# A change to a kernel

A Trainium2 kernel in raw Bass. Each change is traced through the code before it is run; then its result is given, and at the end why.

## The inputs

From the reference program:

~~~python
kernel_name = 'mk_seq_preln_d2_jaxref_r8_b7c2e4'
~~~

The reference program's inputs, by name, type and shape:

~~~text
L0_attn_x: float32 [8, 1024, 128]
L0_attn_Wq: float32 [256, 128]
L0_attn_Wkv_down: float32 [64, 128]
L0_attn_Wk_up: float32 [256, 64]
L0_attn_Wv_up: float32 [256, 64]
L0_attn_Wo: float32 [128, 256]
L0_ffn_gate_w: float32 [14, 128]
L0_ffn_w1: float32 [14, 128, 256]
L0_ffn_b1: float32 [14, 256]
L0_ffn_w2: float32 [14, 256, 128]
L0_ffn_b2: float32 [14, 128]
L1_attn_Wq: float32 [128, 128]
L1_attn_Wk: float32 [128, 128]
L1_attn_Wv: float32 [128, 128]
L1_attn_Wo: float32 [128, 128]
L1_ffn_router_w: float32 [8, 128]
L1_ffn_W1: float32 [8, 128, 512]
L1_ffn_b1: float32 [8, 512]
L1_ffn_W2: float32 [8, 512, 128]
L1_ffn_b2: float32 [8, 128]
~~~

## The kernel

This version passes the check below. Parts that the changes do not touch are left out, as marked.

~~~python
from contextlib import ExitStack
import concourse.bass as bass
from concourse import mybir
F32 = mybir.dt.float32
BF16 = mybir.dt.bfloat16
F16 = mybir.dt.float16
I32 = mybir.dt.int32
U32 = mybir.dt.uint32
ALU = mybir.AluOpType
ACT = mybir.ActivationFunctionType
AX = mybir.AxisListType
P = 128
B, T, D = 8, 1024, 128
NTOK = B * T
TILES = NTOK // P
G = 4
GT = G * P
GROUPS = TILES // G
H0, DH0, LR = 8, 32, 64
HW0 = H0 * DH0
UNITS = B * H0
KT = T // P
# ... lines 23 to 28 left out
E0, F0 = 14, 256
E1, F1 = 8, 512
BT = 256
REGION = NTOK + BT
LN_EPS = 1e-5
# ... lines 34 to 43 left out
def apart(eng, sem, value, passed):
    eng.wait_ge(sem, value)
    eng.sem_inc(passed, 1)
# ... lines 47 to 50 left out
    def sem(name):
        held.append(nc.alloc_semaphore(f"{prefix}_{name}", num=next(ids)))
        return held[-1]
# ... lines 54 to 57 left out
        sem = semaphores(ctx, nc, "c", True)
# ... lines 59 to 78 left out
        def sb(name, shape, dt=F32):
            return ctx.enter_context(nc.sbuf_tensor(name, shape, dt))
        sem = semaphores(ctx, nc, "pj", False)
        wq, wd = sb("wq", [P, HW0]), sb("wd", [P, LR])
        wku, wvu = sb("wku", [LR, HW0]), sb("wvu", [LR, HW0])
        stats, mv, rstd = sb("pj_stats", [P, G, 6]), sb("pj_mv", [P, G, 2]), sb("pj_rstd", [P, G])
        shift = sb("pj_shift", [P, G])
        xn = sb("pj_xn", [P, G, D])
        xT = sb("pj_xT", [P, GT])
# ... lines 88 to 92 left out
        p_xT = ctx.enter_context(nc.psum_tensor("pj_pxT", [P, GT], F32))
# ... lines 94 to 105 left out
        def after(g, n=1):
            return g[0] + (g[1] + n) // 2, (g[1] + n) % 2
        def number(g):
            return g[0] * 2 + g[1]
        def exists(g):
            return not isinstance(number(g), int) or 0 <= number(g) < GROUPS
        def from_first(eng, sem, value):
            if not (isinstance(value, int) and value <= 0):
                eng.wait_ge(sem, value)
        def groups(eng, iteration, first=-2):
            for g in range(first, 2):
                iteration((g // 2, g % 2))
            with eng.Fori(0, B - 3) as r:
                for i in range(2):
                    iteration((r + 1, i))
            for g in range(GROUPS - 4, GROUPS):
                iteration((g // 2, g % 2))
# ... lines 123 to 126 left out
            def load(g):
                sp.dma_start(x_of(g), x_v[:, bass.ds(number(g), 1)].rearrange("p o t d -> p (o t) d")).then_inc(x_arrived[g[1]], 16)
# ... lines 129 to 156 left out
            def turn(g):
                n = number(g)
                pe.wait_ge(xn_d, n + 1)
                from_first(pe, xT_d, n)
                for t in range(G):
                    mm = nc.tensor.transpose(p_xT[:, t * P:(t + 1) * P], xn[:, t, :], c["ident"][:, :])
                mm.then_inc(pxT_d, 1)
# ... lines 164 to 188 left out
            nc.tensor.matmul(norms[:, 0:HW0 + LR], c["ones"][:, :], squares[:, 0:HW0 + LR], start=True, stop=True)
            nc.tensor.matmul(norms[:, 512:512 + HW0], c["ones"][0:LR, :], squares[0:LR, HW0 + LR:2 * HW0 + LR],
                             start=True, stop=True).then_inc(norms_d, 1)
# ... lines 192 to 202 left out
            def normalise(g):
                n = number(g)
                apart(act, rstd_d, 2 * n + 2, passed)
                from_first(act, pxT_d, n)
                for t in range(G):
                    last = nc.scalar.activation(xn[:, t, :], x_of(g)[:, t, :], ACT.Identity,
                                                bias=shift[:, t:t + 1], scale=rstd[:, t:t + 1])
                last.then_inc(xn_d, 1)
# ... lines 211 to 277 left out
                def step(ins):
                    n[0] += 1
                    ins.then_inc(bounds_d, 1)
                    dve.wait_ge(bounds_d, n[0])
# ... lines 282 to 322 left out
def attend(nc, c, q2, k2, v0, o0, inv0, W0, w, ESCALE, wo, wg, oT):
    with ExitStack() as ctx:
        def sb(name, shape, dt=F32):
            return ctx.enter_context(nc.sbuf_tensor(name, shape, dt))
        sem = semaphores(ctx, nc, "at", True)
# ... lines 328 to 342 left out
        p_o = [ctx.enter_context(nc.psum_tensor(f"p_o{i}", [P, 2, Q], F32)) for i in range(2)]
# ... lines 344 to 350 left out
            sem(f"{n}") for n in ("ones", "max_scores", "max_read", "max_row", "max_T",
                                     "max_parts", "max_hi_d", "max_in", "scores", "probs", "pv",
                                     "sum_p", "den", "od", "inv", "o", "passed"))
# ... lines 354 to 356 left out
        def after(r, s, n=1):
            return r + (s + n) // SLOTS, (s + n) % SLOTS
        def before(r, s, n=1):
            return (r, s - n) if s >= n else (r - 1, s - n + SLOTS)
        def exists(r, s, n=0):
            r, s = after(r, s, n)
            return not isinstance(r, int) or r <= LAST
# ... lines 364 to 459 left out
            def normalise(r, s):
                u = r * SLOTS + s
                pool.wait_ge(inv_in[s % 2], ONE + (r * (SLOTS // 2) + s // 2 + 1) * 16)
                pool.wait_ge(o_out[s % 2], ONE + (r * (SLOTS // 2) + s // 2) * 16)
                nc.gpsimd.tensor_tensor(ot[s % 2][:, :], od[s][:, 0, :], inv[s % 2][:, :], ALU.mult).then_inc(o_d, 1)
# ... lines 465 to 519 left out
            nc.tensor.matmul(turn_bank(s)[0:KT, 0:P], rowmax[:, :], c["ident"][:, :], start=True, stop=True,
                             tile_position=(0, 0)).then_inc(max_T, 1)
# ... lines 522 to 547 left out
        def denominators(pe, r, s):
# ... lines 549 to 551 left out
            for k in range(len(POOL_SUMS) + 1, KT):
                last = spread(pe, s, 1, c["ones"][:, 0:DH0], probs[k], False, k == KT - 1,
# ... lines 554 to 592 left out
        def _(act):
# ... lines 594 to 598 left out
            def head(r, s):
                u = r * SLOTS + s
                for k in range(KT):
# ... lines 602 to 608 left out
                    for h in range(2):
                        act.wait_ge(scores, u * SCORES + 2 * k + h + 1)
                        nc.scalar.activation(probs[k][:, h * HALF:(h + 1) * HALF], score_bank(s, k, h)[:, :], ACT.Exp,
                                             scale=ESCALE[:, 0:1]).then_inc(probs_d, 1)
# ... lines 613 to 639 left out
        def _(dve):
# ... lines 641 to 672 left out
            nc.vector.reciprocal(inv[end][:, :], p_o[end][:, 1, :]).then_inc(last_inv, 1)
# ... lines 674 to 676 left out
def block_table(nc, dve, c, count, experts, blocks, tabs, done, n0):
    n = [n0]
    def step(ins):
        ins.then_inc(done, 1)
        n[0] += 1
        dve.wait_ge(done, n[0])
    R = NTOK // BT
    region = tabs["region"]
    step(nc.vector.tensor_scalar(region[:, :], c["iota"][:, 0:experts], float(REGION), None, ALU.mult))
# ... lines 686 to 689 left out
    step(nc.vector.tensor_scalar(cmp[:, 0:R], c["iota"][:, 0:R], float(BT), None, ALU.mult))
# ... lines 691 to 696 left out
    shape = [P, blocks, experts]
    step(nc.vector.tensor_tensor(je, c["iota"][:, 0:blocks].unsqueeze(2).broadcast_to(shape),
                                 upto[:, :].unsqueeze(1).broadcast_to(shape), ALU.is_ge))
    step(nc.vector.tensor_reduce(past[:, :], je, AX.X, ALU.add))
    step(nc.vector.tensor_tensor(je, je, used[:, :].unsqueeze(1).broadcast_to(shape), ALU.mult))
    step(nc.vector.tensor_reduce(first[:, :], je, AX.X, ALU.add))
    step(nc.vector.tensor_tensor(first[:, :], c["iota"][:, 0:blocks], first[:, :], ALU.subtract))
    step(nc.vector.tensor_scalar(first[:, :], first[:, :], float(BT), None, ALU.mult))
    step(nc.vector.tensor_scalar(live[:, :], past[:, :], float(REGION), None, ALU.mult))
    step(nc.vector.tensor_tensor(tabs["row"][:, :], first[:, :], live[:, :], ALU.add))
    step(nc.vector.tensor_scalar(tabs["expert"][:, :], past[:, :], float(experts - 1), None, ALU.min))
def find_rows(nc, dve, tabs, experts, SLOT, done):
    def step(n, ins):
        ins.then_inc(done, 1)
        dve.wait_ge(done, n)
    region, used, upto = tabs["region"], tabs["used"], tabs["upto"]
    slotf, over, jump = tabs["slotf"], tabs["over"], tabs["jump"]
    shape = [P, slotf.shape[1], experts - 1]
    step(1, nc.vector.tensor_tensor(upto[:, :], upto[:, :], used[:, :], ALU.subtract))
# ... lines 716 to 728 stand in the diff
    wide = {"cmp": 128, "region": experts, "used": experts, "upto": experts, "zero": experts, "past": blocks, "first": blocks,
            "ge": max(blocks, NTOK // BT) * experts, "live": blocks, "jump": experts - 1, "slotf": slots,
            "moved": slots}
    tabs = {n: ctx.enter_context(nc.sbuf_tensor(f"{name}_{n}", [P, w], F32)) for n, w in wide.items()}
    tabs["over"] = ctx.enter_context(nc.sbuf_tensor(f"{name}_over", [P, slots, experts - 1], F32))
    for n, w in (("row", blocks), ("expert", blocks), ("tail", experts)):
        tabs[n] = ctx.enter_context(nc.sbuf_tensor(f"{name}_{n}", [P, w], I32))
    return tabs
def zero_surplus(eng, xs, zeros, experts, surplus, out):
    for n in range(surplus):
        rows = slice(experts * REGION + n * BT, experts * REGION + (n + 1) * BT)
        eng.dma_start(xs[rows, :].rearrange("(p t) d -> p t d", p=P), zeros(n)).then_inc(out, 16)
def zero_tails(eng, xs, zeros, tabs, which, experts, out):
    for e in which:
        row = eng.value_load(tabs["tail"][0:1, e:e + 1], min_val=0, max_val=experts * REGION - BT)
        eng.dma_start(xs[bass.ds(row, BT), :].rearrange("(p t) d -> p t d", p=P), zeros(e)).then_inc(out, 16)
def route2(nc, c, X, XN, GATE, SLOT, tabs, o0, xs, wo, wg, oT):
    with ExitStack() as ctx:
        def sb(name, shape, dt=F32):
            return ctx.enter_context(nc.sbuf_tensor(f"r2_{name}", shape, dt))
# ... lines 749 to 814 stand in the diff
            sp.wait_ge(surplus_out, surplus_of(2, E0) * 16)
# ... lines 816 to 1019 stand in the diff
            return ctx.enter_context(nc.sbuf_tensor(f"{name}_{n}", shape, dt))
        sem = semaphores(ctx, nc, name, odd)
        def ps(n, shape):
            return ctx.enter_context(nc.psum_tensor(f"{name}_{n}", shape, F32))
        AHEAD = 4
        NF, NT = F // P, BT // P
        W = row_width(F)
        wb = [sb(f"w{i}", [P, W + D]) for i in range(AHEAD)]
        w1, b1 = [t[:, 0:F] for t in wb], [t[:, F:F + NF] for t in wb]
        w2 = [t[:, F + NF:W].rearrange("p (f d) -> p f d", f=NF) for t in wb]
        b2 = [t[:, W:W + D] for t in wb]
        xb = [sb(f"xb{i}", [P, NT, D + named * (D + 1)]) for i in range(AHEAD)]
        row_of = [sb(f"row_of{i}", [P, NT], I32) for i in range(AHEAD)]
        y = [sb(f"y{i}", [P, NT, D]) for i in range(AHEAD)]
        xT = [sb(f"xT{i}", [P, BT]) for i in range(2)]
        h = [sb(f"h{i}", [P, NF, BT]) for i in range(2)]
        p_xT = [ps(f"p_xT{i}", [P, 512]) for i in range(2)]
        p_h = [ps(f"p_h{i}", [P, max(NF, 2), BT]) for i in range(2)]
        p_y = [ps(f"p_y{i}", [P, 512]) for i in range(2)]
        rows_in = [sem(f"rows_in{i}") for i in range(AHEAD)]
        y_out = [sem(f"y_out{i}") for i in range(AHEAD)]
        pxT_d, xT_d, ph_d, h_d, py_d, plus_d, y_d, sent, taken, passed = (
            sem(n) for n in ("pxT", "xT", "ph", "h", "py", "plus", "y", "sent", "taken", "passed"))
# ... lines 1043 to 1045 left out
        def turn(pe, j, s, q):
            pe.wait_ge(rows_in[s], (q + 1) * 16)
            for t in range(NT):
                mm = nc.tensor.transpose(p_xT[s % 2][:, t * P:(t + 1) * P], xb[s][:, t, 0:D], c["ident"][:, :])
            mm.then_inc(pxT_d, 1)
        def hidden(pe, j, s, q):
            pe.wait_ge(taken, j + 1)
            pe.wait_ge(xT_d, j + 1)
            for f in range(NF):
                mm = nc.tensor.matmul(p_h[s % 2][:, f, :], w1[s][:, f * P:(f + 1) * P], xT[s % 2][:, :], start=True, stop=True)
            mm.then_inc(ph_d, 1)
        def outputs(pe, j, s, q):
            pe.wait_ge(h_d, j + 1)
            pe.wait_ge(y_d, Y0 + j - 1)
            for t in range(NT):
                for f in range(NF):
                    mm = nc.tensor.matmul(p_y[s % 2][:, t * P:(t + 1) * P], h[s % 2][:, f, t * P:(t + 1) * P], w2[s][:, f, :],
                                          start=(f == 0), stop=(f == NF - 1))
            mm.then_inc(py_d, 1)
        def copy_turned(dve, j, s, q):
            dve.wait_ge(pxT_d, j + 1)
            dve.wait_ge(ph_d, PH0 + j - 1)
            nc.vector.tensor_copy(xT[s % 2][:, :], p_xT[s % 2][:, 0:BT]).then_inc(xT_d, 1)
        def activate(act, j, s, q):
            act.wait_ge(ph_d, PH0 + j + 1)
            act.wait_ge(py_d, PY0 + j - 1)
            for f in range(NF):
                last = nc.scalar.activation(h[s % 2][:, f, :], p_h[s % 2][:, f, :], act_fn, bias=b1[s][:, f:f + 1])
            last.then_inc(h_d, 1)
        def add_bias(dve, j, s, q):
            apart(dve, sent, SENT0 + j - AHEAD + 1, passed)
            out_of = p_y[s % 2][:, 0:BT].rearrange("p (t d) -> p t d", t=NT)
            if named:
# ... lines 1079 to 1081 left out
                nc.vector.tensor_tensor(y[s][:, :, :], xb[s][:, :, D + 1:2 * D + 1],
                                        b2[s].unsqueeze(1).broadcast_to([P, NT, D]), ALU.add).then_inc(plus_d, 1)
                apart(dve, py_d, PY0 + j + 1, passed)
                dve.wait_ge(plus_d, j + 1)
                nc.vector.tensor_tensor(y[s][:, :, :], out_of, y[s][:, :, :], ALU.add).then_inc(y_d, 1)
            else:
                dve.wait_ge(py_d, PY0 + j + 1)
                nc.vector.tensor_tensor(y[s][:, :, :], out_of, b2[s].unsqueeze(1).broadcast_to([P, NT, D]), ALU.add).then_inc(y_d, 1)
        def load(sp, j, s, q):
            row = sp.value_load(tabs["row"][0:1, bass.ds(j, 1)], min_val=0, max_val=E * REGION + surplus * BT - BT)
            sp.dma_start(xb[s][:, :, :], xs[bass.ds(row, BT), :].rearrange("(p t) d -> p t d", p=P)).then_inc(rows_in[s], 16)
# ... lines 1093 to 1112 left out
            def step(r, k):
                for offset, part in parts:
                    m = k + offset
                    part(eng, r * AHEAD + m, m % AHEAD, r + m // AHEAD)
# ... lines 1117 to 1182 left out
def linear(nc, c, X, XN, GATE, SLOT, BESTP, HOT, W1, w, ys):
    with ExitStack() as ctx:
        def sb(name, shape, dt=F32):
            return ctx.enter_context(nc.sbuf_tensor(f"ln_{name}", shape, dt))
        sem = semaphores(ctx, nc, "ln", False)
        def ps(name, shape):
            return ctx.enter_context(nc.psum_tensor(f"ln_{name}", shape, F32))
        wqkv, wo, wr = sb("wqkv", [P, 3 * D]), sb("wo", [P, D]), sb("wr", [P, E1])
        slot = [sb(f"slot{i}", [P, G * 2], I32) for i in range(2)]
        rows = [sb(f"rows{i}", [P, G * 2, D]) for i in range(2)]
        moe = sb("moe", [P, G, D])
        stats, mv, rstd, shift, xn, xT = ({k: sb(f"{n}_{k}", shape) for k in "ac"} for n, shape in (
            ("stats", [P, G, 6]), ("mv", [P, G, 2]), ("rstd", [P, G]), ("shift", [P, G]), ("xn", [P, G, D]), ("xT", [P, GT])))
# ... lines 1196 to 1203 left out
        o, oT = sb("o", [P, G, D]), sb("oT", [P, GT])
        top, total = sb("top", [P, G]), sb("total", [P, G])
        shifted, prob, rank = (sb(n, [P, G, E1]) for n in ("shifted", "prob", "rank"))
# ... lines 1207 to 1210 left out
        p_prev, p_st, p_y = ps("p_prev", [P, 512]), ps("p_st", [P, 512]), ps("p_y", [P, G, D])
        S = {n: sem(n) for n in (
            "w_in", "ones", "mask", "x_a", "x_c", "stats_a", "stats_c", "root_a", "root_c",
            "rstd_a", "rstd_c", "xn_a", "xn_c", "pxT_a", "pxT_c", "xT_a", "xT_c", "qkv", "qk", "v", "pqT", "qT",
            "kc", "kv", "st", "raw", "state", "cum", "prev", "prod", "o", "poT", "oT", "y", "kept", "logits", "shift",
            "exp", "passed", "w1_in", "moe", "clip", "den", "num", "sum", "eps", "slots", "gated", "top", "router")}
        rows_in = [sem(f"rows_in{i}") for i in range(2)]
        passed = S["passed"]
        block = ctx.enter_context(nc.Block())
        def after(g, n=1):
            return g[0] + (g[1] + n) // 2, (g[1] + n) % 2
        def number(g):
            return g[0] * 2 + g[1]
        def exists(g):
            return not isinstance(number(g), int) or 0 <= number(g) < GROUPS
        def from_first(eng, name, value):
            if not (isinstance(value, int) and value <= 0):
                eng.wait_ge(S[name], value)
# ... lines 1229 to 1234 left out
        def groups(eng, iteration):
            for g in range(-2, 2):
                iteration((g // 2, g % 2))
            with eng.Fori(0, B - 2) as r:
                for i in range(2):
                    iteration((r + 1, i))
            for g in range(GROUPS - 2, GROUPS + 2):
                iteration((g // 2, g % 2))
        def group_of(T_, g, width=D):
            return T_[:, bass.ds(number(g) * G * width, G * width)].rearrange("p (t d) -> p t d", t=G)
# ... lines 1245 to 1330 left out
                    mm = nc.tensor.transpose(p_T[:, t * P:(t + 1) * P], src[:, t, :], c["ident"][:, :])
# ... lines 1332 to 1348 left out
                nc.tensor.transpose(p_T[:, 0:P], qk[t % 2][:, 0:D], c["ident"][:, :]).then_inc(S["pqT"], 1)
# ... lines 1350 to 1569 left out
            def shift_logits(g):
                n = number(g)
                logits = p_y[:, 0, 0:G * E1].rearrange("p (t e) -> p t e", e=E1)
                dve.wait_ge(S["logits"], n + 1)
                nc.vector.tensor_reduce(top[:, :], logits, AX.X, ALU.max).then_inc(S["top"], 1)
                dve.wait_ge(S["top"], n + 1)
                nc.vector.tensor_tensor(shifted[:, :, :], logits, top[:, :].unsqueeze(2).broadcast_to(wide), ALU.subtract).then_inc(S["shift"], 1)
# ... lines 1577 to 1623 left out
            nc.vector.tensor_scalar(order[:, :], c["iota"][:, 0:E1], -1.0, float(E1), ALU.mult, ALU.add).then_inc(S["eps"], 1)
# ... lines 1625 to 1629 left out
        def sb(name, shape, dt=F32):
            return ctx.enter_context(nc.sbuf_tensor(f"cp_{name}", shape, dt))
        sem = semaphores(ctx, nc, "cp", True)
        ET = [P, E1, TILES]
        p_of, place, tiles_before, reset = (sb(n, ET) for n in ("p_of", "place", "before", "reset"))
        cmp, equal, keep = (sb(n, ET, F16) for n in ("cmp", "equal", "keep"))
        count, level, room, start, zero, first_of = (sb(n, [P, E1]) for n in ("count", "level", "room", "start", "zero", "first_of"))
        SPLIT = P // E1
        PER = NTOK // SPLIT
        own, stri, ones = (sb(n, [P, P], F16) for n in ("own", "stri", "ones"))
        turned, probs, above = sb("turned", [P, E1 // 2, P]), sb("probs", [P, PER]), sb("above", [P, PER])
        trial, rise, base = (sb(n, [P, 1]) for n in ("trial", "rise", "base_"))
        part = sb("part", [P, 1], F16)
        slotf, token = sb("slotf", [P, TILES]), sb("token", [P, TILES])
        R = 4
        xn = [sb(f"xn{s}", [P, G, 2 * D + 1]) for s in range(R)]
        slot = [sb(f"slot{s}", [P, G], I32) for s in range(R)]
        zeros = sb("zeros", [P, E1 + surplus_of(1, E1), BT // P, 2 * D + 1])
# ... lines 1648 to 1651 left out
        step_d, counted, total_d, loop_d, ranks, slots_d, copied, surplus_out, tails_out, passed = (
            sem(n) for n in ("step", "counted", "total", "loop", "ranks", "slots", "copied", "surplus_out", "tails_out", "passed"))
        own_d, hot_d, pturned_d, turned_d, probs_in, tried, level_d, kept_d = (
            sem(n) for n in ("own", "hot", "pturned", "turned", "probs_in", "tried", "level", "kept"))
        tokens_d, sent, masks_d = sem("tokens"), sem("sent"), sem("masks")
        rows_out = [sem(f"rows_out{s}") for s in range(R)]
# ... lines 1658 to 1682 left out
            def step(ins):
                n[0] += 1
                ins.then_inc(step_d, 1)
                dve.wait_ge(step_d, n[0])
# ... lines 1687 to 1763 left out
            def scatter(r, s):
                apart(pool, copied, r * R + s + 1, passed)
                for t in range(G):
                    pool.indirect_dma_start(xs[:, :], bass.IndirectOffsetOnAxis(ap=slot[s][:, t:t + 1], axis=0),
                                            xn[s][:, t, :], None).then_inc(rows_out[s], 16)
# ... lines 1769 to 1798 left out
        def sb(n, shape, dt=F32):
            return ctx.enter_context(nc.sbuf_tensor(n, shape, dt))
# ... lines 1801 to 1860 left out
~~~

## The check

Each version is built for the chip and then run in the instruction-level simulator with its race detector on. The run must end, and the outputs must be finite and agree with the reference within bounds. A version can fail by a data race, a semaphore race, a deadlock, NaN or inf, wrong values, a read of memory that it has not written, or a refusal by the build. The simulator fills memory that was never written with NaN and refuses most reads of bytes that still belong to an earlier tile.

## Change 1, to the kernel above

~~~diff
--- before.py
+++ after.py
@@ -716,13 +716,12 @@
     step(2, nc.vector.scalar_tensor_tensor(out=upto[:, :], in0=upto[:, :], scalar=float(BT), in1=region[:, :],
                                            op0=ALU.mult, op1=ALU.subtract))
     step(3, nc.vector.tensor_tensor(jump[:, :], upto[:, 1:experts], upto[:, 0:experts - 1], ALU.subtract))
-    step(4, nc.vector.tensor_copy(slotf[:, :], SLOT))
-    step(5, nc.vector.tensor_tensor(over[:, :, :], slotf[:, :].unsqueeze(2).broadcast_to(shape),
+    step(4, nc.vector.tensor_tensor(over[:, :, :], slotf[:, :].unsqueeze(2).broadcast_to(shape),
                                     region[:, 1:experts].unsqueeze(1).broadcast_to(shape), ALU.is_ge))
-    step(6, nc.vector.tensor_tensor(over[:, :, :], over[:, :, :], jump[:, :].unsqueeze(1).broadcast_to(shape), ALU.mult))
-    step(7, nc.vector.tensor_reduce(tabs["moved"][:, :], over[:, :, :], AX.X, ALU.add))
-    step(8, nc.vector.tensor_tensor(slotf[:, :], slotf[:, :], tabs["moved"][:, :], ALU.add))
-    step(9, nc.vector.tensor_copy(SLOT, slotf[:, :]))
+    step(5, nc.vector.tensor_tensor(over[:, :, :], over[:, :, :], jump[:, :].unsqueeze(1).broadcast_to(shape), ALU.mult))
+    step(6, nc.vector.tensor_reduce(tabs["moved"][:, :], over[:, :, :], AX.X, ALU.add))
+    step(7, nc.vector.tensor_tensor(slotf[:, :], slotf[:, :], tabs["moved"][:, :], ALU.add))
+    step(8, nc.vector.tensor_copy(SLOT, slotf[:, :]))
 TAIL_STEPS = 2
 def tables(ctx, nc, name, choices, experts):
     blocks, slots = blocks_of(choices, experts), choices * TILES
@@ -749,66 +748,45 @@
         sem = semaphores(ctx, nc, "r2", False)
         def ps(name, shape):
             return ctx.enter_context(nc.psum_tensor(f"r2_{name}", shape, F32))
-        R = 4
-        xn = [sb(f"xn{s}", [P, G, D]) for s in range(R)]
-        slot = [sb(f"slot{s}", [P, G * 2], I32) for s in range(R)]
-        stats, mv, rstd = sb("stats", [P, G, 6]), sb("mv", [P, G, 2]), sb("rstd", [P, G])
-        shift = sb("shift", [P, G])
-        xT = sb("xT", [P, GT])
-        top, total = sb("top", [P, G]), sb("total", [P, G])
-        prob = sb("prob", [P, G, E0])
-        best, at = sb("best", [P, G, 8]), sb("at", [P, G, 8], U32)
-        atf, slotf = sb("atf", [P, G, 2]), sb("slotf", [P, G, 2])
-        hot, both = sb("hot", [P, G, 2, E0]), sb("both", [P, G, E0])
-        seen = sb("seen", [P, G + 1, E0])
-        now = sb("now", [P, E0])
-        start = sb("start", [P, E0])
-        place, placed = sb("place", [P, G, E0]), sb("placed", [P, G, 2, E0])
+        ST = KT
+        oT = oT + [sb(f"oT{i}", [P, 2, GT]) for i in range(2, 4)]
+        slot = [sb(f"slot{i}", [P, ST * 2], I32) for i in range(2)]
+        stats, mv = [sb(f"stats{i}", [P, ST, 6]) for i in range(2)], [sb(f"mv{i}", [P, ST, 2]) for i in range(2)]
+        rstd, shift = [sb(f"rstd{i}", [P, ST]) for i in range(2)], [sb(f"shift{i}", [P, ST]) for i in range(2)]
+        xT = [sb(f"xT{i}", [P, GT]) for i in range(2)]
+        top, totals, sums, prob = sb("top", [P, ST]), sb("totals", [P, TILES]), sb("sums", [P, TILES]), sb("prob", [P, ST, E0])
+        best, at = sb("best", [P, ST, 8]), sb("at", [P, ST, 8], U32)
+        hot, both, placed = sb("hot", [P, 2, ST, E0]), sb("both", [P, ST, E0]), sb("placed", [P, 2, ST, E0])
+        now, start, base = sb("now", [P, E0]), sb("start", [P, E0]), sb("base", [P, E0])
         zeros = sb("zeros", [P, BT // P, D])
-        p_y, p_xT = ps("p_y", [P, G, D]), ps("p_xT", [P, GT])
+        p_y, p_xT = [ps(f"p_y{i}", [P, G, D]) for i in range(2)], [ps(f"p_xT{i}", [P, GT]) for i in range(2)]
         p_g, p_pos = ps("p_g", [P, 512]), ps("p_pos", [P, 512])
-        gate_ps = p_g[:, 0:G * E0].rearrange("p (t e) -> p t e", e=E0)
-        pos_ps = p_pos[:, 0:G * E0].rearrange("p (t e) -> p t e", e=E0)
-        (y_d, x_d, stats_d, var_d, root_d, rstd_d, xn_d, pxT_d, xT_d, kept_d, gate_d, top_d, shift_d, exp_d,
-         choice, hot_d, now_d, pos_d, places, slot_d, seen_d, sent, count_d, tabs_d, zeros_d, surplus_out, noted, found, passed) = (
-            sem(n) for n in ("y", "x", "stats", "var", "root", "rstd", "xn", "pxT", "xT", "kept", "gate",
-                             "top", "shift", "exp", "choice", "hot", "now", "pos", "places", "slot", "seen", "sent", "count",
-                             "tabs", "zeros", "surplus_out", "noted", "found", "passed"))
+        gate_ps = p_g[:, 0:ST * E0].rearrange("p (t e) -> p t e", e=E0)
+        pos_ps = p_pos[:, 0:(ST + 1) * E0].rearrange("p (t e) -> p t e", e=E0)
+        (y_d, x_d, stats_d, var_d, root_d, rstd_d, xn_d, pxT_d, xT_d, gate_d, top_d, shift_d, exp_d,
+         choice, best_d, hot_d, pos_d, pos_read, base_d, places, slot_d, gates_d, tabs_d, zeros_d, set_d,
+         surplus_out, rows_out, found, passed) = (
+            sem(n) for n in ("y", "x", "stats", "var", "root", "rstd", "xn", "pxT", "xT", "gate", "top", "shift", "exp",
+                             "choice", "best", "hot", "pos", "pos_read", "base", "places", "slot", "gates",
+                             "tabs", "zeros", "set", "surplus_out", "rows_out", "found", "passed"))
         tails_out = [sem(f"tails_out{i}") for i in range(2)]
-        oT_in = [sem(f"oT_in{i}") for i in range(2)]
-        rows_out = [sem(f"rows_out{s}") for s in range(R)]
-        SENT0 = KEPT0 = R
+        oT_in = [sem(f"oT_in{i}") for i in range(4)]
         block = ctx.enter_context(nc.Block())
-        def after(g, n=1):
-            return g[0] + (g[1] + n) // R, (g[1] + n) % R
-        def number(g):
-            return g[0] * R + g[1]
-        def exists(g):
-            return not isinstance(number(g), int) or 0 <= number(g) < GROUPS
         def from_first(eng, sem, value):
-            if not (isinstance(value, int) and value <= 0):
+            if value > 0:
                 eng.wait_ge(sem, value)
-        def groups(eng, iteration):
-            for g in range(3):
-                iteration((0, g))
-            with eng.Fori(0, GROUPS // R - 1) as r:
-                for m in range(3, 3 + R):
-                    iteration((r + m // R, m % R))
-            for g in range(GROUPS - R + 3, GROUPS + 3):
-                iteration((g // R, g % R))
         def group_of(T_, g):
-            return T_[:, bass.ds(number(g) * GT, GT)].rearrange("p (t d) -> p t d", t=G)
+            return T_[:, g * GT:(g + 1) * GT].rearrange("p (t d) -> p t d", t=G)
         @block.sync
         def _(sp):
-            def load(g):
-                n, i = number(g), g[1] % 2
-                apart(sp, y_d, n - 1, passed)
+            for n in range(2, GROUPS):
+                b, i = n // 2, n % 2
+                if n >= 4:
+                    apart(sp, y_d, n - 3, passed)
                 for cc in range(2):
-                    b = g[0] * (R // 2) + g[1] // 2
-                    sp.dma_start(oT[i][:, cc, :], o0[bass.ds(b * H0 + cc * 4, 4), :, i * GT:(i + 1) * GT]
-                                 .rearrange("h d t -> (h d) t")).then_inc(oT_in[i], 16)
-            groups(sp, lambda g: load(g) if exists(g) and not (isinstance(number(g), int) and number(g) < 2) else None)
-            sp.wait_ge(zeros_d, 3)
+                    sp.dma_start(oT[n % 4][:, cc, :], o0[b * H0 + cc * 4:b * H0 + cc * 4 + 4, :, i * GT:(i + 1) * GT]
+                                 .rearrange("h d t -> (h d) t")).then_inc(oT_in[n % 4], 16)
+            sp.wait_ge(zeros_d, 1)
             zero_surplus(sp, xs, lambda n: zeros[:, :, :], E0, surplus_of(2, E0), surplus_out)
             sp.wait_ge(tabs_d, 1 + TAIL_STEPS)
             zero_tails(sp, xs, lambda e: zeros[:, :, :], tabs, range(0, E0 // 2), E0, tails_out[0])
@@ -816,204 +794,214 @@
             sp.wait_ge(tails_out[0], E0 // 2 * 16)
         @block.tensor
         def _(pe):
-            def attention(g):
-                n, i = number(g), g[1] % 2
-                if not (isinstance(n, int) and n < 2):
-                    pe.wait_ge(oT_in[i], (g[0] * (R // 2) + g[1] // 2) * 32)
-                from_first(pe, x_d, n)
+            def attention(b, i):
+                n = 2 * b + i
+                if n >= 2:
+                    pe.wait_ge(oT_in[n % 4], (n // 4 + (n % 4 >= 2)) * 32)
+                from_first(pe, x_d, n - 1)
                 for t in range(G):
                     for cc in range(2):
-                        mm = nc.tensor.matmul(p_y[:, t, :], oT[i][:, cc, t * P:(t + 1) * P], wo[:, cc, :],
+                        mm = nc.tensor.matmul(p_y[i][:, t, :], oT[n % 4][:, cc, t * P:(t + 1) * P], wo[:, cc, :],
                                               start=(cc == 0), stop=(cc == 1))
                 mm.then_inc(y_d, 1)
-            def turn(g):
-                n = number(g)
-                pe.wait_ge(xn_d, n + 1)
-                from_first(pe, xT_d, n)
-                for t in range(G):
-                    mm = nc.tensor.transpose(p_xT[:, t * P:(t + 1) * P], xn[g[1]][:, t, :], c["ident"][:, :])
+            def turn(b, i):
+                pe.wait_ge(xn_d, 2 * b + i + 1)
+                from_first(pe, xT_d, 2 * b + i - 1)
+                for t in range(G):
+                    mm = nc.tensor.transpose(p_xT[i][:, t * P:(t + 1) * P], group_of(XN, 2 * b + i)[:, t, :], c["ident"][:, :])
                 mm.then_inc(pxT_d, 1)
-            def logits(g):
-                n = number(g)
-                pe.wait_ge(xT_d, n + 1)
-                from_first(pe, shift_d, n)
-                for t in range(G):
-                    mm = nc.tensor.matmul(gate_ps[:, t, :], xT[:, t * P:(t + 1) * P], wg[:, :], start=True, stop=True)
+            def logits(b, i):
+                pe.wait_ge(xT_d, 2 * b + i + 1)
+                if i == 0:
+                    from_first(pe, shift_d, b)
+                for t in range(G):
+                    mm = nc.tensor.matmul(gate_ps[:, i * G + t, :], xT[i][:, t * P:(t + 1) * P], wg[:, :], start=True, stop=True)
                 mm.then_inc(gate_d, 1)
-            def ranks(g):
-                n = number(g)
-                pe.wait_ge(hot_d, n + 1)
-                pe.wait_ge(seen_d, (n + 1) * G)
-                nc.tensor.matmul(pos_ps, c["stri"][:, :], both[:, :, :], start=True, stop=False)
-                nc.tensor.matmul(pos_ps, c["ones"][:, :], seen[:, 0:G, :], start=False, stop=True).then_inc(pos_d, 1)
-            def iteration(g):
-                if exists(after(g, -1)):
-                    turn(after(g, -1))
-                    logits(after(g, -1))
-                if exists(after(g, -2)):
-                    ranks(after(g, -2))
-                if exists(after(g)):
-                    attention(after(g))
-            pe.wait_ge(zeros_d, 3)
-            attention((0, 0))
-            groups(pe, iteration)
-            pe.wait_ge(seen_d, GROUPS * G + 1)
-            nc.tensor.matmul(p_pos[:, 0:E0], c["ones"][:, :], seen[:, 0, :], start=True, stop=True).then_inc(count_d, 1)
+            def ranks(b):
+                pe.wait_ge(hot_d, b + 1)
+                pe.wait_ge(set_d, 2)
+                from_first(pe, pos_read, b)
+                from_first(pe, base_d, b)
+                nc.tensor.matmul(pos_ps, c["ident"][:, :], base[:, :].unsqueeze(1).broadcast_to([P, ST + 1, E0]),
+                                 start=True, stop=False, skip_group_check=True)
+                nc.tensor.matmul(pos_ps[:, 0:ST, :], c["stri"][:, :], both[:, :, :], start=False, stop=False, skip_group_check=True)
+                for t in range(ST):
+                    mm = nc.tensor.matmul(pos_ps[:, t + 1:ST + 1, :], c["ones"][:, :], both[:, t:t + 1, :].broadcast_to([P, ST - t, E0]),
+                                          start=False, stop=(t == ST - 1), skip_group_check=True)
+                mm.then_inc(pos_d, 1)
+            for b in range(2):
+                for i in range(2):
+                    attention(b, i)
+            for b in range(B):
+                for i in range(2):
+                    turn(b, i)
+                for i in range(2):
+                    logits(b, i)
+                if b + 2 < B:
+                    attention(b + 2, 0)
+                ranks(b)
+                if b + 2 < B:
+                    attention(b + 2, 1)
         @block.scalar
         def _(act):
-            def normalise(g):
-                n, s = number(g), g[1]
-                apart(act, rstd_d, 2 * n + 2, passed)
-                apart(act, sent, SENT0 + n - R + 1, passed)
-                apart(act, kept_d, KEPT0 + n - R + 1, passed)
-                for t in range(G):
-                    last = nc.scalar.activation(xn[s][:, t, :], group_of(X, g)[:, t, :], ACT.Identity,
-                                                bias=shift[:, t:t + 1], scale=rstd[:, t:t + 1])
+            def roots(b):
+                act.wait_ge(var_d, b + 1)
+                nc.scalar.activation(rstd[b % 2][:, :], rstd[b % 2][:, :], ACT.Sqrt).then_inc(root_d, 1)
+            def normalise(b, i):
+                act.wait_ge(rstd_d, 2 * b + 2)
+                for t in range(G):
+                    last = nc.scalar.activation(group_of(XN, 2 * b + i)[:, t, :], group_of(X, 2 * b + i)[:, t, :], ACT.Identity,
+                                                bias=shift[b % 2][:, i * G + t:i * G + t + 1], scale=rstd[b % 2][:, i * G + t:i * G + t + 1])
                 last.then_inc(xn_d, 1)
-            def iteration(g):
-                n, before = number(g), after(g, -1)
-                if exists(before):
-                    normalise(before)
-                    act.wait_ge(pxT_d, n)
-                    from_first(act, gate_d, n - 1)
-                    nc.scalar.copy(xT[:, :], p_xT[:, :]).then_inc(xT_d, 1)
-                    nc.scalar.copy(group_of(XN, before), xn[before[1]][:, :, :]).then_inc(kept_d, 1)
-                if exists(g):
-                    act.wait_ge(var_d, n + 1)
-                    nc.scalar.activation(rstd[:, :], rstd[:, :], ACT.Sqrt).then_inc(root_d, 1)
-                if exists(before):
-                    act.wait_ge(shift_d, n)
-                    nc.scalar.activation(prob[:, :, :], prob[:, :, :], ACT.Exp).then_inc(exp_d, 1)
-            act.sem_inc(kept_d, KEPT0)
-            groups(act, iteration)
+            def copy_turned(b, i):
+                act.wait_ge(pxT_d, 2 * b + i + 1)
+                from_first(act, gate_d, 2 * b + i - 1)
+                nc.scalar.copy(xT[i][:, :], p_xT[i][:, :]).then_inc(xT_d, 1)
+            def exponentials(b):
+                act.wait_ge(shift_d, b + 1)
+                nc.scalar.activation(prob[:, :, :], prob[:, :, :], ACT.Exp).then_inc(exp_d, 1)
+            def keep_bests(b):
+                act.wait_ge(choice, 2 * b + 2)
+                nc.scalar.copy(GATE[:, b * ST * 2:(b + 1) * ST * 2].rearrange("p (t k) -> p t k", k=2), best[:, :, 0:2]).then_inc(gates_d, 1)
+            def keep_base(b):
+                act.wait_ge(pos_d, b + 1)
+                nc.scalar.copy(base[:, :], pos_ps[:, ST, :]).then_inc(base_d, 1)
+            roots(0)
+            for i in range(2):
+                normalise(0, i)
+            for b in range(B):
+                for i in range(2):
+                    copy_turned(b, i)
+                exponentials(b)
+                if b + 1 < B:
+                    roots(b + 1)
+                    for i in range(2):
+                        normalise(b + 1, i)
+                keep_bests(b)
+                keep_base(b)
             act.wait_ge(tabs_d, 1 + TAIL_STEPS)
             zero_tails(act, xs, lambda e: zeros[:, :, :], tabs, range(E0 // 2, E0), E0, tails_out[1])
             act.wait_ge(tails_out[1], (E0 - E0 // 2) * 16)
         @block.vector
         def _(dve):
-            def chain(sem, base):
-                n = [0]
-                def step(ins):
-                    n[0] += 1
-                    ins.then_inc(sem, 1)
-                    dve.wait_ge(sem, base + n[0])
-                return step
-            def add_attention(g):
-                n = number(g)
+            def add_attention(b, i):
+                n, k = 2 * b + i, b % 2
                 dve.wait_ge(y_d, n + 1)
-                nc.vector.tensor_tensor(group_of(X, g), group_of(X, g), p_y[:, :, :], ALU.add).then_inc(x_d, 1)
-                apart(dve, x_d, n + 1, passed)
-                for t in range(G):
-                    last = nc.vector.bn_stats(stats[:, t, :], group_of(X, g)[:, t, :])
+                nc.vector.tensor_tensor(group_of(X, n), group_of(X, n), p_y[i][:, :, :], ALU.add).then_inc(x_d, 1)
+                dve.wait_ge(x_d, n + 1)
+                for t in range(G):
+                    last = nc.vector.bn_stats(stats[k][:, i * G + t, :], group_of(X, n)[:, t, :])
                 last.then_inc(stats_d, 1)
-                apart(dve, stats_d, 2 * n + 1, passed)
-                for t in range(G):
-                    last = nc.vector.bn_aggr(mv[:, t, :], stats[:, t, :])
+                dve.wait_ge(stats_d, 2 * n + 1)
+                for t in range(G):
+                    last = nc.vector.bn_aggr(mv[k][:, i * G + t, :], stats[k][:, i * G + t, :])
                 last.then_inc(stats_d, 1)
-                dve.wait_ge(stats_d, 2 * n + 2)
-                from_first(dve, xn_d, n)
-                nc.vector.tensor_scalar(rstd[:, :], mv[:, :, 1], LN_EPS, None, ALU.add).then_inc(var_d, 1)
-            def scales(g):
-                n = number(g)
-                dve.wait_ge(root_d, n + 1)
-                nc.vector.reciprocal(rstd[:, :], rstd[:, :]).then_inc(rstd_d, 1)
-                from_first(dve, xn_d, n)
-                dve.wait_ge(rstd_d, 2 * n + 1)
-                nc.vector.scalar_tensor_tensor(out=shift[:, :], in0=mv[:, :, 0], scalar=-1.0, in1=rstd[:, :],
+                if i == 1:
+                    dve.wait_ge(stats_d, 2 * n + 2)
+                    from_first(dve, xn_d, 2 * b - 2)
+                    nc.vector.tensor_scalar(rstd[k][:, :], mv[k][:, :, 1], LN_EPS, None, ALU.add).then_inc(var_d, 1)
+            def scales(b):
+                k = b % 2
+                dve.wait_ge(root_d, b + 1)
+                nc.vector.reciprocal(rstd[k][:, :], rstd[k][:, :]).then_inc(rstd_d, 1)
+                dve.wait_ge(rstd_d, 2 * b + 1)
+                nc.vector.scalar_tensor_tensor(out=shift[k][:, :], in0=mv[k][:, :, 0], scalar=-1.0, in1=rstd[k][:, :],
                                                op0=ALU.mult, op1=ALU.mult).then_inc(rstd_d, 1)
-            def shift_logits(g):
-                n = number(g)
-                dve.wait_ge(gate_d, n + 1)
+            def shift_logits(b):
+                dve.wait_ge(gate_d, 2 * b + 2)
                 nc.vector.tensor_reduce(top[:, :], gate_ps, AX.X, ALU.max).then_inc(top_d, 1)
-                dve.wait_ge(top_d, n + 1)
-                nc.vector.tensor_tensor(prob[:, :, :], gate_ps, top[:, :].unsqueeze(2).broadcast_to([P, G, E0]),
+                dve.wait_ge(top_d, b + 1)
+                nc.vector.tensor_tensor(prob[:, :, :], gate_ps, top[:, :].unsqueeze(2).broadcast_to([P, ST, E0]),
                                         ALU.subtract).then_inc(shift_d, 1)
-            def choose(g):
-                n = number(g)
-                step = chain(choice, n * 10)
-                dve.wait_ge(exp_d, n + 1)
-                step(nc.vector.tensor_reduce(total[:, :], prob[:, :, :], AX.X, ALU.add))
-                step(nc.vector.reciprocal(total[:, :], total[:, :]))
-                step(nc.vector.tensor_tensor(prob[:, :, :], prob[:, :, :], total[:, :].unsqueeze(2).broadcast_to([P, G, E0]), ALU.mult))
-                dve.sem_inc(passed, 1)
-                for t in range(G):
+            def best_two(b):
+                dve.wait_ge(exp_d, b + 1)
+                from_first(dve, gates_d, b)
+                for t in range(ST):
                     last = nc.vector.max(best[:, t, :], prob[:, t, :])
-                step(last)
-                dve.sem_inc(passed, 1)
-                for t in range(G):
+                last.then_inc(choice, 1)
+                nc.vector.tensor_reduce(totals[:, b * ST:(b + 1) * ST], prob[:, :, :], AX.X, ALU.add).then_inc(choice, 1)
+            def find_experts(b):
+                dve.wait_ge(choice, 2 * b + 1)
+                for t in range(ST):
                     last = nc.vector.max_index(at[:, t, :], best[:, t, :], prob[:, t, :])
-                step(last)
-                step(nc.vector.tensor_copy(atf[:, :, :], at[:, :, 0:2]))
-                step(nc.vector.tensor_tensor(hot[:, :, :, :], c["iota"][:, 0:E0].unsqueeze(1).unsqueeze(1).broadcast_to([P, G, 2, E0]),
-                                             atf[:, :, :].unsqueeze(3).broadcast_to([P, G, 2, E0]), ALU.is_equal))
-                nc.vector.tensor_tensor(both[:, :, :], hot[:, :, 0, :], hot[:, :, 1, :], ALU.add).then_inc(hot_d, 1)
-                dve.wait_ge(hot_d, n + 1)
-                count = chain(seen_d, n * G)
-                from_first(dve, pos_d, n)
-                count(nc.vector.tensor_copy(seen[:, 0, :], seen[:, G, :]))
-                for t in range(G - 1):
-                    count(nc.vector.tensor_tensor(seen[:, t + 1, :], seen[:, t, :], both[:, t, :], ALU.add))
-                nc.vector.tensor_tensor(seen[:, G, :], seen[:, G - 1, :], both[:, G - 1, :], ALU.add).then_inc(now_d, 1)
-                step(nc.vector.tensor_tensor(total[:, :], best[:, :, 0], best[:, :, 1], ALU.add))
-                step(nc.vector.tensor_scalar(total[:, :], total[:, :], 1e-10, None, ALU.max))
-                step(nc.vector.reciprocal(total[:, :], total[:, :]))
-                nc.vector.tensor_tensor(GATE[:, bass.ds(n * G * 2, G * 2)].rearrange("p (t k) -> p t k", k=2), best[:, :, 0:2],
-                                        total[:, :].unsqueeze(2).broadcast_to([P, G, 2]), ALU.mult)
-            def find_slots(g):
-                n, s = number(g), g[1]
-                step = chain(places, n * 3)
-                dve.wait_ge(pos_d, n + 1)
-                step(nc.vector.tensor_tensor(place[:, :, :], pos_ps, start[:, :].unsqueeze(1).broadcast_to([P, G, E0]), ALU.add))
-                step(nc.vector.tensor_tensor(placed[:, :, :, :], hot[:, :, :, :], place[:, :, :].unsqueeze(2).broadcast_to([P, G, 2, E0]), ALU.mult))
-                step(nc.vector.tensor_reduce(slotf[:, :, :], placed[:, :, :, :], AX.X, ALU.add))
-                nc.vector.tensor_copy(slot[s][:, :], slotf[:, :, :].rearrange("p t k -> p (t k)")).then_inc(slot_d, 1)
-                nc.vector.tensor_copy(SLOT[:, bass.ds(n * G * 2, G * 2)], slotf[:, :, :].rearrange("p t k -> p (t k)")).then_inc(noted, 1)
-                dve.wait_ge(now_d, n + 1)
-            def iteration(g):
-                before, choosing = after(g, -1), after(g, -2)
-                leading = isinstance(number(choosing), int) and number(choosing) == 0
-                if exists(before):
-                    scales(before)
-                if exists(choosing):
-                    choose(choosing)
-                if leading:
-                    find_slots(choosing)
-                if exists(g):
-                    add_attention(g)
-                if exists(before):
-                    shift_logits(before)
-                if exists(choosing) and not leading:
-                    find_slots(choosing)
-            nc.vector.tensor_scalar(start[:, :], c["iota"][:, 0:E0], float(REGION), None, ALU.mult).then_inc(zeros_d, 1)
+                last.then_inc(best_d, 1)
+            def mark_experts(b):
+                dve.wait_ge(best_d, 2 * b + 1)
+                for k in range(2):
+                    last = nc.vector.scalar_tensor_tensor(out=hot[:, k, :, :], in0=at[:, :, k].unsqueeze(2).broadcast_to([P, ST, E0]), scalar=1.0,
+                                                          in1=c["iota"][:, 0:E0].unsqueeze(1).broadcast_to([P, ST, E0]),
+                                                          op0=ALU.mult, op1=ALU.is_equal)
+                last.then_inc(best_d, 1)
+                dve.wait_ge(best_d, 2 * b + 2)
+                from_first(dve, pos_d, b)
+                nc.vector.tensor_tensor(both[:, :, :], hot[:, 0, :, :], hot[:, 1, :, :], ALU.add).then_inc(hot_d, 1)
+            def find_slots(b):
+                dve.wait_ge(pos_d, b + 1)
+                nc.vector.tensor_tensor(placed[:, :, :, :], hot[:, :, :, :],
+                                        pos_ps[:, 0:ST, :].unsqueeze(1).broadcast_to([P, 2, ST, E0]), ALU.mult).then_inc(pos_read, 1)
+                dve.wait_ge(pos_read, b + 1)
+                nc.vector.tensor_reduce(tabs["slotf"][:, b * ST * 2:(b + 1) * ST * 2].rearrange("p (t k) -> p k t", k=2), placed[:, :, :, :],
+                                        AX.X, ALU.add).then_inc(places, 1)
+            def gates():
+                pairs = GATE[:, :].rearrange("p (t k) -> p t k", k=2)
+                dve.wait_ge(gates_d, B)
+                dve.wait_ge(choice, 2 * B)
+                nc.vector.reciprocal(totals[:, :], totals[:, :]).then_inc(gates_d, 1)
+                dve.wait_ge(gates_d, B + 1)
+                nc.vector.tensor_tensor(pairs, pairs, totals[:, :].unsqueeze(2).broadcast_to([P, TILES, 2]), ALU.mult).then_inc(gates_d, 1)
+                dve.wait_ge(gates_d, B + 2)
+                nc.vector.tensor_tensor(sums[:, :], pairs[:, :, 0], pairs[:, :, 1], ALU.add).then_inc(gates_d, 1)
+                dve.wait_ge(gates_d, B + 3)
+                nc.vector.tensor_scalar(sums[:, :], sums[:, :], 1e-10, None, ALU.max).then_inc(gates_d, 1)
+                dve.wait_ge(gates_d, B + 4)
+                nc.vector.reciprocal(sums[:, :], sums[:, :]).then_inc(gates_d, 1)
+                dve.wait_ge(gates_d, B + 5)
+                nc.vector.tensor_tensor(pairs, pairs, sums[:, :].unsqueeze(2).broadcast_to([P, TILES, 2]), ALU.mult)
+            nc.vector.tensor_scalar(start[:, :], c["iota"][:, 0:E0], float(REGION), None, ALU.mult).then_inc(set_d, 1)
+            nc.vector.tensor_scalar(base[:, :], c["iota"][:, 0:E0], float(REGION), None, ALU.mult).then_inc(set_d, 1)
             nc.vector.memset(zeros[:, :, :], 0.0).then_inc(zeros_d, 1)
-            nc.vector.memset(seen[:, :, :], 0.0).then_inc(zeros_d, 1)
-            dve.wait_ge(zeros_d, 3)
-            groups(dve, iteration)
-            nc.vector.tensor_copy(seen[:, 0, :], seen[:, G, :]).then_inc(seen_d, 1)
-            dve.wait_ge(count_d, 1)
-            nc.vector.tensor_copy(now[:, :], p_pos[:, 0:E0]).then_inc(tabs_d, 1)
+            for i in range(2):
+                add_attention(0, i)
+            scales(0)
+            for i in range(2):
+                add_attention(1, i)
+            for b in range(B):
+                shift_logits(b)
+                best_two(b)
+                if b + 1 < B:
+                    scales(b + 1)
+                find_experts(b)
+                mark_experts(b)
+                if b + 2 < B:
+                    add_attention(b + 2, 0)
+                if b == B - 1:
+                    gates()
+                find_slots(b)
+                if b + 2 < B:
+                    add_attention(b + 2, 1)
+            dve.wait_ge(set_d, 2)
+            dve.wait_ge(base_d, B)
+            nc.vector.tensor_tensor(now[:, :], base[:, :], start[:, :], ALU.subtract).then_inc(tabs_d, 1)
             dve.wait_ge(tabs_d, 1)
             block_table(nc, dve, c, now[:, :], E0, blocks_of(2, E0), tabs, tabs_d, 1)
-            dve.wait_ge(noted, GROUPS)
+            dve.wait_ge(places, B)
+            dve.wait_ge(slot_d, B)
             find_rows(nc, dve, tabs, E0, SLOT[:, :], found)
         @block.gpsimd
         def _(pool):
-            def scatter(g):
-                s = g[1]
-                apart(pool, slot_d, number(g) + 1, passed)
-                for t in range(G):
-                    for k in range(2):
-                        pool.indirect_dma_start(xs[:, :], bass.IndirectOffsetOnAxis(ap=slot[s][:, t * 2 + k:t * 2 + k + 1], axis=0),
-                                                xn[s][:, t, :], None).then_inc(rows_out[s], 16)
-            def iteration(g):
-                if exists(after(g, -2)):
-                    scatter(after(g, -2))
-                q, s = after(g, -3)
-                if exists((q, s)):
-                    apart(pool, rows_out[s], (q + 1) * G * 2 * 16, sent)
-            pool.sem_inc(sent, SENT0)
-            groups(pool, iteration)
-            pool.wait_ge(rows_out[R - 1], GROUPS // R * G * 2 * 16)
+            for b in range(B):
+                pool.wait_ge(places, b + 1)
+                if b >= 2:
+                    pool.wait_ge(rows_out, (b - 1) * ST * 2 * 16)
+                nc.gpsimd.tensor_copy(slot[b % 2][:, :], tabs["slotf"][:, b * ST * 2:(b + 1) * ST * 2]).then_inc(slot_d, 1)
+                apart(pool, slot_d, b + 1, passed)
+                for i in range(2):
+                    for t in range(G):
+                        for k in range(2):
+                            n = (i * G + t) * 2 + k
+                            pool.indirect_dma_start(xs[:, :], bass.IndirectOffsetOnAxis(ap=slot[b % 2][:, n:n + 1], axis=0),
+                                                    group_of(XN, 2 * b + i)[:, t, :], None).then_inc(rows_out, 16)
+            pool.wait_ge(rows_out, B * ST * 2 * 16)
 def experts(nc, c, name, odd, E, F, act_fn, tabs, blocks, surplus, weights, xs, ys, named):
     with ExitStack() as ctx:
         def sb(n, shape, dt=F32):
~~~

### Trace

1. Hunks in order.
 - `find_rows` drops the copy of SLOT into `slotf`; steps become 1 to 8.
 - `route2` declarations: ST = 8. `oT` gains two buffers and per-group `xn` goes (XN is used directly). `slot` becomes two buffers of [P,16]; `stats`, `mv`, `rstd`, `shift` and `xT` become pairs. `p_y` and `p_xT` become pairs; `rows_out` becomes one semaphore instead of four, `oT_in` four.
 - Sync: loads into `oT[n % 4]`.
 - Tensor: attention, turn and logits per group; `ranks` per batch with a running `base`.
 - Scalar: roots, normalise into XN, copies, `keep_bests`, `keep_base`.
 - Vector: whole order rewritten, gates done at the end.
 - Pool: converts slots from `tabs["slotf"]`, scatters 16 DMAs per batch.

2. Space. PSUM: two `p_y` of 2 KiB, two `p_xT` of 2 KiB, `p_g` and `p_pos` make six of eight banks. `pos_ps` is 9*14 = 126 columns, `gate_ps` 112, each in one bank. SBUF: four `xn` (8 KiB) leave, two `oT` (8 KiB) and one `xT` (2 KiB) come, the rest is small. The full total cannot be formed.

3. `oT` ring. Do loads and uses line up? n=2 and n=3 go into new buffers, and `oT_in[2]` is awaited at (0+1)*32. n=4 loads after `y_d` >= 1 and is awaited on `oT_in[0]` at 32. n=6 is awaited on `oT_in[2]` at 64, and its load waits `y_d` >= 3, that is attention 2, which itself waited for 32. n=15 waits `oT_in[3]` at (3+1)*32 = 128. Each wait covers all DMAs issued on that semaphore so far, so no mixing is possible.

4. PSUM pairs. attention(n) waits `x_d` >= n-1, so adds up to n-2 have freed `p_y[i]`. turn(n) waits `xT_d` >= n-1 and frees `p_xT[i]` alike; copy_turned waits `gate_d` >= n-1 before rewriting `xT[i]`. logits(b,0) waits `shift_d` >= b, so the previous reading of `gate_ps` is over. These hold for n=0, 5 and 15.

5. Layer norm buffers. For b=2, `rstd[0]` is rewritten after `from_first(dve, xn_d, 2 * b - 2)`, value 2: both groups of batch 0 are normalised. `scales(2)` comes later, so `shift[0]` is free too. `roots(b)` waits `var_d` >= b+1, normalise waits `rstd_d` >= 2b+2. XN has one place per group, so the scatter source is never rewritten.

6. Deadlock walk. Vector adds 0 and 1, scales(0), adds 2 and 3; PE attention 2 and 3 need `x_d` 1 and 2. Scalar roots(0), normalise(0), copies, exponentials(0) after shift(0), roots(1) after add 3. PE attention 4 needs `x_d` 3, ranks(0) needs `hot_d` 1 from mark(0), then `pos_d` 1 frees find_slots(0) and keep_base(0). Attention 5 precedes add 5. At b=3 the same order holds, with `base_d` 3 from keep_base(2). At b=7, gates() waits `gates_d` 8, which keep_bests(7) gives after `choice` 16; neither needs ranks(7). No cycle.

7. Ranks arithmetic. The first matmul uses start=True over all 126 columns, setting every bit; the rest accumulate. For t=0 the output is columns groups 1..8 with rhs [P,8,14], for t=7 group 8 with [P,1,14]. Group ST ends as base plus all counts; group t has base plus earlier tiles plus the triangular term. Values stay under 14*8448 = 118272, exact as fp32 integers. The final `now = base - start` is the count.

8. Does anything order the two readers of `p_pos`? Vector's `placed` reads `pos_ps[:, 0:ST, :]` after `pos_d` >= b+1; Scalar's `nc.scalar.copy(base[:, :], pos_ps[:, ST, :])` waits for the same count. They are the same bank and partitions. The Trainium skill's PSUM page states that ScalarE and VectorE reads of one bank and quadrant collide, reads against reads included. No wait separates them, so a bank collision is possible from b=0. Whether the check reports two reads is not shown.

9. Choice and gates. `choice` counts two per batch: `find_experts` waits 2b+1, `keep_bests` 2b+2. best is rewritten only after `gates_d` >= b. `best_d` counts 2b+1 and 2b+2. Vector's own increments of `gates_d` start only after 8 arrived. `hot` layout [P,2,ST,E0] and the reduce output "p k t" give `slotf` index t*2+k, matching the scatter index n.

10. `find_rows`. `slotf` is filled for all 128 columns, `places` >= 8 and `slot_d` >= 8 precede its rewrite. Another caller of `find_rows` would be in left-out lines; none is printed.

11. Pool scatter, with numbers. Batch 0: copy to `slot[0]`, 16 indirect DMAs each adding 16 on `rows_out`, 256 in all. Batch 1: `b >= 2` is false, so no wait on DMAs; `slot[1]` is written and 16 more DMAs go out on the same semaphore, up to 512. Batch 2: `pool.wait_ge(rows_out, (b - 1) * ST * 2 * 16)` is >= 256, then `slot[0]` is overwritten.

12. Does 256 mean that batch 0 is finished? Up to 32 DMAs are in flight. The DMA page says two DMAs in flight on one semaphore can fill each other's count, as 16 engines finish independently and completion is not FIFO per issuing engine. Thus 240 increments from batch 0 and 16 from batch 1 meet the wait while a batch 0 DMA still uses `slot[0]`. Nothing else in the Pool loop orders this: `places` and `slot_d` say nothing of DMAs. The same occurs at b=3 (512 of 768) through b=7 (1536 of 1792). The removed code had `rows_out[s]` per buffer, with each count awaited in full. Only the last wait, 2048, is sound.

13. Weighing. Values, shapes and the cross-engine order otherwise hold. Two faults stand: the read-read sharing of `p_pos`, met earlier but perhaps not reported, and the partial wait on shared `rows_out`, which exists structurally at every batch from 2 on and is a wait that different increments can meet. The latter is the likelier report: a semaphore race is forecast, with the bank conflict second.

Verdict before the run: it fails with a semaphore race (chance of passing: 22 in 100).

### Result

The version failed with a data race.

~~~text
PsumBankConflict: PSUM bank conflict (core 0): Activation READ(r2_p_pos) and the earlier DVE READ(r2_p_pos) both use PSUM bank 5, partitions 0-31, and nothing orders them: the earlier instruction is DVE instruction #1598 and engine Activation is only synchronized with DVE instructions through #1588.
Prior Instruction I-18652 : DVE TensorTensor wait:S[r2_pos]>=1 out=[dt.float32@r2_placed_set:[[224, 128], [1, 224]]] in=[dt.float32@r2_hot_set:[[224, 128], [1, 224]], dt.float32@r2_p_pos_set:[[512, 128], [0, 2], [1, 112]]] op=AluOpType.mult  update:S[r2_pos_read]++1
Current Instruction I-18289 : ACT TensorCopy wait:S[r2_pos]>=1 out=[dt.float32@r2_base_set:[[14, 128], [1, 14]]] in=[dt.float32@r2_p_pos_set+112:[[512, 128], [1, 14]]]  update:S[r2_base]++1
~~~

## Trying a fix

Step 8 found this: DVE #1598 is find_slots' `placed` read and the Activation TensorCopy is keep_base, both on bank 5. ACT needs `pos_read` as well as `pos_d`; waiting there leaves Vector undelayed. Step 12's shared `rows_out` is mended too, one semaphore per `slot` buffer.

~~~diff
--- before.py
+++ after.py
@@ -766,10 +766,11 @@
         (y_d, x_d, stats_d, var_d, root_d, rstd_d, xn_d, pxT_d, xT_d, gate_d, top_d, shift_d, exp_d,
          choice, best_d, hot_d, pos_d, pos_read, base_d, places, slot_d, gates_d, tabs_d, zeros_d, set_d,
-         surplus_out, rows_out, found, passed) = (
+         surplus_out, found, passed) = (
             sem(n) for n in ("y", "x", "stats", "var", "root", "rstd", "xn", "pxT", "xT", "gate", "top", "shift", "exp",
                              "choice", "best", "hot", "pos", "pos_read", "base", "places", "slot", "gates",
-                             "tabs", "zeros", "set", "surplus_out", "rows_out", "found", "passed"))
+                             "tabs", "zeros", "set", "surplus_out", "found", "passed"))
         tails_out = [sem(f"tails_out{i}") for i in range(2)]
         oT_in = [sem(f"oT_in{i}") for i in range(4)]
+        rows_out = [sem(f"rows_out{i}") for i in range(2)]
         block = ctx.enter_context(nc.Block())
         def from_first(eng, sem, value):
@@ -866,4 +867,5 @@
             def keep_base(b):
                 act.wait_ge(pos_d, b + 1)
+                act.wait_ge(pos_read, b + 1)
                 nc.scalar.copy(base[:, :], pos_ps[:, ST, :]).then_inc(base_d, 1)
             roots(0)
@@ -993,5 +995,5 @@
                 pool.wait_ge(places, b + 1)
                 if b >= 2:
-                    pool.wait_ge(rows_out, (b - 1) * ST * 2 * 16)
+                    pool.wait_ge(rows_out[b % 2], b // 2 * ST * 2 * 16)
                 nc.gpsimd.tensor_copy(slot[b % 2][:, :], tabs["slotf"][:, b * ST * 2:(b + 1) * ST * 2]).then_inc(slot_d, 1)
                 apart(pool, slot_d, b + 1, passed)
@@ -1001,6 +1003,7 @@
                             n = (i * G + t) * 2 + k
                             pool.indirect_dma_start(xs[:, :], bass.IndirectOffsetOnAxis(ap=slot[b % 2][:, n:n + 1], axis=0),
-                                                    group_of(XN, 2 * b + i)[:, t, :], None).then_inc(rows_out, 16)
-            pool.wait_ge(rows_out, B * ST * 2 * 16)
+                                                    group_of(XN, 2 * b + i)[:, t, :], None).then_inc(rows_out[b % 2], 16)
+            for i in range(2):
+                pool.wait_ge(rows_out[i], B // 2 * ST * 2 * 16)
 def experts(nc, c, name, odd, E, F, act_fn, tabs, blocks, surplus, weights, xs, ys, named):
     with ExitStack() as ctx:
~~~

The copy to `base` now follows Vector's read of the bank, and `ranks(b + 1)` still waits for both readers. No cycle forms: `find_slots(b)` needs `ranks(b)`, and at b=7 `gates()` needs only `keep_bests(7)`, ahead of `keep_base(7)`. Each `rows_out[i]` wait covers every increment issued on it: 256, 512, 768, finally 1024. One more semaphore is used, 36 against 37 before the change. A caller of `find_rows` in left-out lines, or a hidden value fault, remains possible. Chance of passing: 84 in 100.

The patched version passed the check.

The run confirms that a `pos_read` wait before the copy to `base` removes the conflict; the patched version was not run on a chip. It cures the fault, giving up the overlap of the two reads. "ACT needs `pos_read` as well as `pos_d`" is false: `pos_read` implies `pos_d`. "Leaves Vector undelayed" is too: `find_slots(b + 1)` waits for `ranks(b + 1)`, which waits for `base_d`. No run tested the `rows_out` hunk alone.

## Why change 1 failed

The deciding rule is on the Trainium skill's PSUM page: two engines may not use one bank and quadrant at once, reads against reads included. Disjoint columns give no protection.

Before the change, Vector alone read `p_pos`: `find_slots` took `pos_ps`, and the final copy to `now` came later on the same queue. The new `keep_base` brought in the second reader.

On a chip, overlapping reads would raise `PSUM_COLLISION` and mostly return wrong slots or bases (not run).

The trace in hindsight. Step 8 found the exact pair but left it open with "Whether the check reports two reads is not shown". The check's list of failures names a data race without naming bank conflicts, but the skill page quoted in that step counts two reads, and the result files this conflict as a data race. Step 13 then ranked it below the semaphore fault as "perhaps not reported", so the verdict was right that the version fails but wrong in naming a semaphore race. The conflict is there from batch 0, while the `rows_out` fault needs batch 2.

Steps 11 and 12 stand as arithmetic: 16 DMAs give 256, and 240 plus 16 from the next batch can meet the wait. The increments of batch 1 are ordered neither after that wait nor after the increments it counts, so the hazard is real, though no run shows it reported. The patched version does not have it: `rows_out` becomes two semaphores, and `rows_out[b % 2]` is awaited at `b // 2 * ST * 2 * 16`, which is 256 at batch 2, all that had been issued on it.

To carry over. When a change gives a second engine an access to a PSUM bank and quadrant that another engine also uses, look for a wait, or a chain of waits, that orders the two accesses, even when both are reads: a common producer count does not order them, and disjoint columns of one bank do not help.
